# A change to a kernel

A Trainium2 kernel in raw Bass. Each change is traced through the code before it is run; then its result is given, and at the end why.

## The inputs

The reference program's inputs, by name, type and shape:

~~~text
x: float32 [8, 128, 256]
ctx_2048: float32 [8, 128, 256]
L0_xattn_ln1_w: float32 [256]
L0_xattn_ln1_b: float32 [256]
L0_xattn_ln2_w: float32 [256]
L0_xattn_ln2_b: float32 [256]
L0_xattn_maa_x: float32 [256]
L0_xattn_maa_w1: float32 [256, 160]
L0_xattn_maa_w2: float32 [5, 32, 256]
L0_xattn_maa_stack: float32 [5, 256]
L0_xattn_time_decay: float32 [256]
L0_xattn_decay_w1: float32 [256, 64]
L0_xattn_decay_w2: float32 [64, 256]
L0_xattn_faaaa: float32 [32, 8]
L0_xattn_Wr: float32 [256, 256]
L0_xattn_Wk: float32 [256, 256]
L0_xattn_Wv: float32 [256, 256]
L0_xattn_Wg: float32 [256, 256]
L0_xattn_Wo: float32 [256, 256]
L0_xattn_gn_w: float32 [256]
L0_xattn_gn_b: float32 [256]
L0_xattn_ffn_maa_k: float32 [256]
L0_xattn_ffn_maa_r: float32 [256]
L0_xattn_ffn_Wk: float32 [256, 256]
L0_xattn_ffn_Wr: float32 [256, 256]
L0_xattn_ffn_Wv: float32 [256, 256]
L1_xattn_Wqkv0: float32 [3072, 128]
L1_xattn_Wqkv1: float32 [3072, 128]
L1_xattn_Winj0: float32 [3072, 128]
L1_xattn_Winj1: float32 [3072, 128]
L1_xattn_Wo: float32 [128, 1024]
L1_xattn_bo: float32 [128]
L1_xattn_r_w_bias: float32 [16, 64]
~~~

## The kernel

This version passes the check below. Parts that the changes do not touch are left out, as marked.

~~~python
from contextlib import ExitStack
import concourse.bass as bass
from concourse import mybir
F32 = mybir.dt.float32
F32R = mybir.dt.float32r
ALU = mybir.AluOpType
ACT = mybir.ActivationFunctionType
AX = mybir.AxisListType
P = 128
B = 8
T = 128
E = 256
ET = E // P
SD = 8
HT = P // SD
H0 = E // SD
MIX = 5
XM = 32
XD = 64
EPS = 1e-5
NH = 16
DH = 64
NP = NH // 2
HD = NH * DH
SCALE = DH ** -0.5
MIX_ORDER = [1, 0, 2, 3, 4]
SLOT_W, SLOT_K, SLOT_V, SLOT_R, SLOT_G = range(MIX)
MIX_USES = [("mix0", [0, 1]), ("mix1", [2, 3]), ("mix2", [4])]
CONSTS = [("ln1_w", ET), ("ln1_b", ET), ("ln2_w", ET), ("ln2_b", ET), ("maa_x", ET), ("maa", MIX * ET),
# ... lines 30 to 35 left out
NCONST = _n
L0W = ["Wk", "Wr", "Wv", "Wg", "Wo", "fWk", "fWr", "fWv"]
SCHEDULE = {
# ... lines 39 to 47 left out
ORDER = [name for p in range(NP) for phase in ("start", "a", "b", "c")
         for name in SCHEDULE.get((p, phase), [])]
L1_STAGES = ["split", "V00", "V01", "V10", "V11", "Y'", "YT'", "OT'"]
NO_SCRATCH = ["split", "ln1", "xhat", "scan0", "scan1", "scan2", "scan3", "hrstd", "xhat2"]
STEP_USES = [name for name in ORDER if name not in NO_SCRATCH]
L0_USES = [name for name in STEP_USES if name not in L1_STAGES]
SECTIONS = {
# ... lines 55 to 60 left out
LOOP_STEPS = B - 2
START_STEPS = 5
SETUP_STEPS = START_STEPS + 8
def scratch_plan():
    plan, total, of_bank = {}, 0, [0, 0]
    for section, uses in SECTIONS.items():
# ... lines 67 to 76 left out
def rwkv_then_attention(nc, x, ctx_in, consts, state0, l0w, maa_w1, maa_w2, decay_w1, decay_w2,
                        wqkv, winj, wo1, out):
    plan = scratch_plan()
    with ExitStack() as stack:
        def sb(name, shape, dt=F32):
            return stack.enter_context(nc.sbuf_tensor(name, shape, dt))
        def psum(name, shape, dt=F32):
            return stack.enter_context(nc.psum_tensor(name, shape, dt))
        def sem(name):
            return stack.enter_context(nc.semaphore(name))
# ... lines 87 to 152 left out
        v_hi = sb("v_hi", [P, ET, NP, 3 * DH], F32R)
        v_lo = sb("v_lo", [P, ET, NP, 3 * DH], F32R)
        nmax = sb("nmax", [P, 2, 2, ET])
        prob = sb("prob", [P, 2, 2, ET, E])
        probT_hi = sb("probT_hi", [P, 2, 2, ET, E], F32R)
        probT_lo = sb("probT_lo", [P, 2, 2, ET, E], F32R)
        wv_in = [prob[:, :, :, :, :].rearrange("p a h i j -> p a (h i j)"),
                 vrep[:, :, :, :].rearrange("p n d x -> p (n d x)")]
        rden = sb("rden", [P, E])
        attnT = sb("attnT", [P, NP, E])
        y_sb = sb("y_sb", [P, E])
        yn = y_sb[:, :].rearrange("p (t n) -> p t n", t=ET)
        st3 = sb("st3", [P, ET, 6])
        mv3 = sb("mv3", [P, ET, 2])
        ve3 = sb("ve3", [P, ET])
        rstd3 = sb("rstd3", [P, ET])
        o_sb = sb("o_sb", [P, E])
        qk_ps = psum("qk_ps", [P, 2, E])
        s_ps = [psum(f"s_ps{h}", [P, ET, E]) for h in range(2)]
        t_ps = [psum(f"t_ps{h}", [P, ET, E]) for h in range(2)]
        o_ps = psum("o_ps", [P, 2, E])
        scr = [psum(f"scr{n}", [P, 512]) for n in range(2)]
        x_in, u_loaded, out_stored = sem("x_in"), sem("u_loaded"), sem("out_stored")
        in_cst, in_mix, in_l0a, in_l0b, in_l1a, in_wv0, in_wv1, in_wo1 = (sem(f"in_{n}") for n in ("cst", "mix", "l0a", "l0b", "l1a", "wv0", "wv1", "wo1"))
        setup = sem("setup")
        w2a_zeroed = sem("w2a_zeroed")
        wv_hi_s, wv_lo_s = sem("wv_hi_s"), sem("wv_lo_s")
        scr_ready = sem("scr_ready")
# ... lines 181 to 197 left out
        qk_hi_s = sem("qk_hi_s")
        qk_s = sem("qk_s")
        zu_hi_s, zu_lo_s = sem("zu_hi_s"), sem("zu_lo_s")
        score_s = sem("score_s")
        max_s = sem("max_s")
        prob_s = sem("prob_s")
        turn_s = sem("turn_s")
        probT_hi_s, probT_s = sem("probT_hi_s"), sem("probT_s")
        pv_s = sem("pv_s")
        rden_s = sem("rden_s")
        attn_s = sem("attn_s")
        y_s = sem("y_s")
        stats3, mean3, eps3, rstd3_s, yn_s = (sem(n) for n in ("stats3", "mean3", "eps3", "rstd3_s", "yn_s"))
        block = stack.enter_context(nc.Block())
        def col(name, n=0):
            return cst[:, COL[name] + n:COL[name] + n + 1]
        def l0_weight(name):
            return l0w_sb[:, L0W.index(name), :, :]
        def use(section, name, b):
            bank, before, bank_before, step, bank_step = plan[section, name]
            if section != "loop":
                return bank, before + 1, bank_before
            return bank, b * step + (before + 1 - step), b * bank_step + (bank_before - bank_step)
        def included(section, name):
            if name in L1_STAGES:
                return section in ("loop", "last") or (section == "first" and not name.endswith("'")) or (
                    section == "tail" and name.endswith("'"))
            return section in ("prologue", "first", "loop")
        def stages(section, slot, phase):
            return [name for name in SCHEDULE.get((slot, phase), []) if included(section, name)]
        def pair_values(v, oh, lt):
            return v[:, lt, 4 * oh:4 * oh + 4, :].rearrange("p n (b d) -> p n b d", b=3)[:, :, 0:3:2, :]
        def spread_v(n):
            t, dh = n // 2, n % 2
            src = v_sb[:, t * P:(t + 1) * P].rearrange("p (h d) -> p d h", d=SD)[:, dh * 4:dh * 4 + 4, :]
            dst = vrep[:, n, :, :].rearrange("p d (h k) -> p d h k", k=SD)
            return dst, src[:, :, :, None].to_broadcast([P, 4, HT, SD])
        def run_steps(eng, step, tail=None):
            step("first", 0)
            with eng.Fori(1, B - 1) as b:
                step("loop", b)
            step("last", B - 1)
            if tail:
                tail()
        @block.sync
        def _(sp):
            sp.dma_start(x_sb[:, :], x[0]).then_inc(x_in, 16)
            sp.dma_start(cst[:, :], consts).then_inc(in_cst, 16)
            sp.dma_start(w1_sb[:, :, :], maa_w1).then_inc(in_mix, 16)
            sp.wait_ge(w2a_zeroed, 1)
            for m in range(4):
                rows = slice(m * XM, (m + 1) * XM)
                sp.dma_start(w2a_sb[rows, m, :], maa_w2[rows, :]).then_inc(in_mix, 16)
            sp.dma_start(w2b_sb[:, :], maa_w2[4 * XM:5 * XM, :]).then_inc(in_mix, 16)
            sp.dma_start(dw1_sb[:, :, :], decay_w1).then_inc(in_l0a, 16)
            sp.dma_start(dw2_sb[:, :], decay_w2).then_inc(in_l0a, 16)
            sp.dma_start(s0_all[:, :, :, :], state0).then_inc(in_cst, 16)
            sp.dma_start(l0w_sb[:, 0:4, :, :], l0w[:, 0:4]).then_inc(in_l0a, 16)
            sp.dma_start(l0w_sb[:, 4:8, :, :], l0w[:, 4:8]).then_inc(in_l0b, 16)
            sp.dma_start(u_in[:, :], ctx_in[0]).then_inc(u_loaded, 16)
            for n, w in enumerate((wqkv, winj)):
                sp.dma_start(wqk_sb[:, n, :, :], w[:, :, 0:2 * HD]).then_inc(in_l1a, 16)
            sp.dma_start(wo1_sb[:, :, :], wo1).then_inc(in_wo1, 16)
            sp.dma_start(wv_in[0], wqkv[:, :, 2 * HD:3 * HD]).then_inc(in_wv0, 16)
            sp.wait_ge(scr_ready, use("prologue", "red", -1)[1])
            sp.dma_start(wv_in[1], winj[:, :, 2 * HD:3 * HD]).then_inc(in_wv1, 16)
            def load_next(section, b):
                bank, _, before = use(section, "wo", b - 1)
                sp.wait_ge(scr_free[bank], before + 1)
                sp.dma_start(x_sb[:, :], x[b + 1]).then_inc(x_in, 16)
                sp.wait_ge(u_s, b + 1)
                sp.dma_start(u_in[:, :], ctx_in[b + 1]).then_inc(u_loaded, 16)
            def store(section, b):
                bank, _, before = use(section, "OT'", b + 1)
                sp.wait_ge(scr_free[bank], before + 1)
                sp.dma_start(out[b], o_sb[:, :]).then_inc(out_stored, 16)
            load_next("prologue", 0)
            load_next("first", 1)
            with sp.Fori(1, B - 2) as b:
                store("loop", b - 1)
                load_next("loop", b + 1)
            store("loop", B - 3)
            store("last", B - 2)
            store("tail", B - 1)
            sp.wait_ge(out_stored, 16 * B)
        @block.gpsimd
        def _(pool):
            done = 0
            def chained(ins):
                nonlocal done
                done += 1
                ins.then_inc(setup, 1)
                pool.wait_ge(setup, done)
            def copy(dst, src, shape):
                ones = one[:, :]
                while len(ones.shape) < len(shape):
                    ones = ones[:, None]
                return pool.tensor_tensor(dst, src, ones.to_broadcast(shape), ALU.mult)
            def rsqrt(var, ve, rstd, n, wait_var, eps_sem, rstd_sem, val):
                pool.wait_ge(wait_var, val)
                pool.tensor_tensor(ve, var, eps_row[:, 0:n], ALU.add).then_inc(eps_sem, 1)
                pool.wait_ge(eps_sem, val)
                pool.tensor_tensor(rstd, ve, minus_half[:, 0:n], ALU.pow).then_inc(rstd_sem, 1)
            def shifted_rows(c):
                n = COL["prev"]
                prev = cst[:, n:n + 2 * B * ET].rearrange("p (r b t) -> p r b t", r=2, b=B)
                pool.tensor_copy(xn[:, :, 0:1], prev[:, 0, bass.ds(c, 1), :].rearrange("p b t -> p t b")).then_inc(prev1_s, 1)
            def shifted_row2(c):
                n = COL["prev"]
                prev = cst[:, n:n + 2 * B * ET].rearrange("p (r b t) -> p r b t", r=2, b=B)
                pool.tensor_copy(xn2[:, :, 0:1], prev[:, 1, bass.ds(c, 1), :].rearrange("p b t -> p t b")).then_inc(prev2_s, 1)
            def first_states(c):
                pool.tensor_copy(states[:, :, :, 0:1],
                                 s0_all[:, bass.ds(c, 1), :, :].rearrange("p b t d -> p t d b")).then_inc(s0_s, 1)
            def mix_add(section, c, n):
                name, slots = MIX_USES[n]
                bank, _, before = use(section, name, c - 1)
                pool.wait_ge(scr_free[bank], before + 1)
                a, z = slots[0], slots[-1] + 1
                xb = xn[:, None, :, 1:T + 1].to_broadcast([P, z - a, ET, T])
                pool.tensor_tensor(x5[:, a:z, :, :], x5[:, a:z, :, :], xb, ALU.add).then_inc(x5_s, 1)
            def spread(c):
                pool.wait_ge(v_s, c + 1)
                for n in range(2, 4):
                    dst, src = spread_v(n)
                    last = copy(dst, src, [P, 4, HT, SD]) if n == 2 else pool.tensor_copy(dst, src)
                    last.then_inc(vrep_s[n], 1)
            def receive(c, n):
                t, dh = n // 2, n % 2
                d = slice(dh * 4, dh * 4 + 4)
                pool.wait_ge(scan_s, 4 * c + n + 1)
                r = kr_sb[:, 1, t:t + 1, :].to_broadcast([P, 4, T])
                pool.tensor_tensor(kv[:, n, :, :], states[:, t, d, 0:T], r, ALU.mult).then_inc(rs_s, 1)
            def stage(section, b, name):
                c = b + 1
                if name == "ln1":
                    rsqrt(mv1[:, 1:2], ve1[:, :], rstd1[:, :], 1, mean1, eps1, rstd1_s, c + 1)
                    shifted_rows(c)
                if name in ("mix0", "mix1", "mix2"):
                    mix_add(section, c, int(name[3]))
                if name == "vg":
                    first_states(c)
                    shifted_row2(c)
                    spread(c)
                if name in ("scan0", "scan1", "scan2", "scan3"):
                    receive(c, int(name[4]))
                if name == "red":
                    pool.wait_ge(gn_s, 7 * c + 7)
                    pool.tensor_tensor(hrstd[:, :], hve[:, :], minus_half[:, :], ALU.pow).then_inc(hrstd_s, 1)
                if name == "wo":
                    rsqrt(mv2[:, 1:2], ve2[:, :], rstd2[:, :], 1, mean2, eps2, rstd2_s, c + 1)
                if name == "split":
                    pool.wait_ge(zu_hi_s, b + 1)
                    for n, src in enumerate((z_sb, u_sb)):
                        last = pool.tensor_tensor(zu_lo[:, n, :], src[:, :], zu_hi[:, n, :], ALU.subtract)
                    last.then_inc(zu_lo_s, 1)
                if name == "YT'":
                    rsqrt(mv3[:, :, 1], ve3[:, :], rstd3[:, :], ET, mean3, eps3, rstd3_s, b)
            def keep_z(section, b):
                if section != "first":
                    pool.wait_ge(y_s, b)
                pool.wait_ge(z_s, b + 1)
                pool.tensor_tensor(zres[:, :], z_sb[:, :], col("bo").to_broadcast([P, E]), ALU.add).then_inc(zres_s, 1)
            def take_u(b):
                pool.wait_ge(proj_s, NP * b)
                pool.wait_ge(u_loaded, 16 * (b + 1))
                copy(u_sb[:, :], u_in[:, :], [P, E]).then_inc(u_s, 1)
            def step(section, b):
                if included(section, "ln1"):
                    stage(section, b, "ln1")
                for p in range(NP):
                    for phase in "abc":
                        for name in stages(section, p, phase):
                            stage(section, b, name)
                    if p == 4:
                        keep_z(section, b)
                    if p == 6 and section != "last":
                        take_u(b + 1)
            chained(pool.memset(carrier[:, :], 0.0))
            chained(pool.memset(minus_half[:, :], -0.5))
            chained(pool.memset(eps_row[:, :], EPS))
# ... lines 379 to 386 left out
                                       base=0, pattern=[[-SD, HT]], channel_multiplier=1))
            chained(pool.affine_select(out=head_ones[:, :], in_=head_ones[:, :], compare_op=ALU.is_ge, fill=0.0,
                                       base=SD - 1, pattern=[[SD, HT]], channel_multiplier=-1))
            chained(pool.memset(select[:, :, :], 0.0))
            chained(pool.tensor_copy(select[:, :, SD], head_ones[:, :]))
            chained(pool.memset(one[:, :], 1.0))
            chained(pool.memset(v_hi[:, :, :, DH:2 * DH].bitcast(F32), 1.0))
            chained(pool.memset(v_lo[:, :, :, DH:2 * DH].bitcast(F32), 0.0))
            for name in ORDER[1:]:
                if included("prologue", name):
                    stage("prologue", -1, name)
                if name == "mix2":
                    pool.wait_ge(u_loaded, 16)
                    pool.tensor_copy(u_sb[:, :], u_in[:, :]).then_inc(u_s, 1)
            pool.wait_ge(wv_lo_s, 2)
            run_steps(pool, step, lambda: stage("tail", B, "YT'"))
        @block.scalar
        def _(act):
            def l0_scratch(section, c, name):
                bank, ready, _ = use(section, name, c - 1)
                act.wait_ge(scr_ready, ready)
                return scr[bank], scr_free[bank]
            def mix_tanh(section, c):
                ps, free = l0_scratch(section, c, "mixin")
                act.activation(xxx[:, :], ps[:, 0:T], ACT.Tanh)
                act.activation(xxx4[:, :], ps[0:XM, T:2 * T], ACT.Tanh).then_inc(free, 1)
            def decay_tanh(section, c):
                ps, free = l0_scratch(section, c, "dec1")
                act.activation(dtanh, ps[0:XD, 0:T], ACT.Tanh).then_inc(free, 1)
            def decay_exp(section, c):
                ps, free = l0_scratch(section, c, "dec2")
                for t in range(ET):
                    last = act.activation(w_sb[:, t, :], ps[:, t * T:(t + 1) * T], ACT.Exp, bias=col("decay", t))
                last.then_inc(free, 1)
                _, _, before = use(section, "dec2", c - 1)
                act.wait_ge(free, before + 1)
                act.activation(w_sb[:, :, :], w_sb[:, :, :], ACT.Exp, scale=-1.0).then_inc(w_s, 1)
            def key_receptance(section, c):
                ps, free = l0_scratch(section, c, "kr")
                act.activation(kr_sb[:, :, :, :], ps[:, :].rearrange("p (a t n) -> p a t n", a=2, t=ET),
                               ACT.Copy).then_inc(free, 1)
            def value_gate(section, c):
                ps, free = l0_scratch(section, c, "vg")
                g = ps[:, E:2 * E].rearrange("p (t n) -> p t n", t=ET)
                act.activation(v_sb[:, :], ps[:, 0:E], ACT.Copy).then_inc(v_s, 1)
                act.activation(g_sb[:, :, :], g, ACT.Copy)
                act.activation(gate[:, :, :], g, ACT.Tanh, scale=0.5).then_inc(free, 1)
                act.wait_ge(v_s, c + 1)
                for n in range(2):
                    dst, src = spread_v(n)
                    act.activation(dst, src, ACT.Copy).then_inc(vrep_s[n], 1)
            def norm_affine(section, c):
                ps, free = l0_scratch(section, c, "attT")
                for t in range(ET):
                    last = act.activation(yT[:, t, :], ps[:, t * T:(t + 1) * T], ACT.Identity,
                                          scale=col("gn_w", t), bias=col("gn_b", t))
                last.then_inc(free, 1)
            def ffn_act(section, c):
                ps, free = l0_scratch(section, c, "kkrr")
                act.activation(krelu[:, :, :], ps[:, 0:E].rearrange("p (t n) -> p t n", t=ET),
                               ACT.Relu)
                act.activation(rtanh[:, :], ps[:, E:2 * E], ACT.Tanh, scale=0.5).then_inc(free, 1)
            def qk_out(g, p):
                par = p % 2
                act.wait_ge(proj_s, NP * g + p + 1)
                act.activation(q_hi[:, par, :], qk_ps[:, 0, :], ACT.Identity, bias=col("q_bias", p))
                act.activation(k_hi[:, par, :], qk_ps[:, 1, :], ACT.Copy, scale=SCALE).then_inc(qk_hi_s, 1)
            def exps(g, p, h):
                par = p % 2
                act.wait_ge(max_s, 16 * g + 2 * p + h + 1)
                for it in range(ET):
                    last = act.activation(prob[:, par, h, it, :], s_ps[h][:, it, :], ACT.Exp,
                                          bias=nmax[:, par, h, it:it + 1])
                last.then_inc(prob_s, 1)
            def turned(b, p):
                for h in range(2):
                    act.wait_ge(turn_s, 16 * b + (2 * p + h + 1))
                    act.activation(probT_hi[:, p % 2, h, :, :], t_ps[h][:, :, :], ACT.Copy).then_inc(probT_hi_s, 1)
            def by_pair(ps):
                return ps[:, :].rearrange("p (n h d) -> p n h d", n=4, h=2)
            def values(section, b, name):
                bank, ready, _ = use(section, name, b)
                act.wait_ge(scr_ready, ready)
                oh, lt = int(name[1]), int(name[2])
                act.activation(pair_values(v_hi, oh, lt), by_pair(scr[bank]), ACT.Copy).then_inc(v_hi_s, 1)
            def stage(section, b, name):
                parts = {"mixin": mix_tanh, "dec1": decay_tanh, "dec2": decay_exp, "kr": key_receptance,
                         "vg": value_gate, "attT": norm_affine, "kkrr": ffn_act}
                if name in parts:
                    parts[name](section, b + 1)
                if name.startswith("V"):
                    values(section, b, name)
                if name == "split":
                    act.wait_ge(z_s, b + 1)
                    act.activation(zu_hi[:, 0, :], z_sb[:, :], ACT.Copy)
                    act.wait_ge(u_s, b + 1)
                    act.activation(zu_hi[:, 1, :], u_sb[:, :], ACT.Copy).then_inc(zu_hi_s, 1)
            def step(section, b):
                if section != "first":
                    turned(b - 1, NP - 1)
                qk_out(b, 0)
                for p in range(NP):
                    exps(b, p, 0)
                    exps(b, p, 1)
                    for name in stages(section, p, "a"):
                        stage(section, b, name)
                    if p < NP - 1:
                        qk_out(b, p + 1)
                    if p > 0:
                        turned(b, p - 1)
                    for name in stages(section, p, "b") + stages(section, p, "c"):
                        stage(section, b, name)
            act.wait_ge(in_cst, 32)
            for name in ORDER:
                if included("prologue", name):
                    stage("prologue", -1, name)
                if name == "vg":
                    act.wait_ge(in_wv0, 16)
                    act.activation(wv_hi[:, 0, :, :], wv_in[0], ACT.Copy).then_inc(wv_hi_s, 1)
                if name == "attT":
                    act.wait_ge(in_wv1, 16)
                    act.activation(wv_hi[:, 1, :, :], wv_in[1], ACT.Copy).then_inc(wv_hi_s, 1)
            act.wait_ge(wv_lo_s, 2)
            run_steps(act, step, lambda: turned(B - 1, NP - 1))
        @block.vector
        def _(dve):
            def wait_apart(s, val):
                dve.wait_ge(s, val)
                dve.tensor_copy(carrier[:, 1:2], carrier[:, 0:1])
            def scratch(section, b, name):
                bank, ready, _ = use(section, name, b)
                dve.wait_ge(scr_ready, ready)
                return scr[bank], scr_free[bank]
            def layer_stats(src, wait, val, st, mv, st_sem, mv_sem, n):
                dve.wait_ge(wait, val)
                dve.bn_stats(st, src).then_inc(st_sem, 1)
                wait_apart(st_sem, n)
                dve.bn_aggr(mv, st).then_inc(mv_sem, 1)
            def normalise(dst, src, mv, rstd, wait, n, ready):
                dve.wait_ge(wait, n)
                dve.tensor_scalar(dst, src, mv[:, 0:1], rstd[:, 0:1], ALU.subtract, ALU.mult).then_inc(ready, 1)
            def shift_in(section, c, name, dst, ln, prev, diff, diff_sem):
                ps, free = scratch(section, c - 1, name)
# ... lines 530 to 533 left out
                dve.wait_ge(prev, c + 1)
                dve.wait_ge(free, use(section, name, c - 1)[2] + 1)
                dve.tensor_tensor(diff[:, :, :], dst[:, :, 0:T], dst[:, :, 1:T + 1], ALU.subtract).then_inc(diff_sem, 1)
                dve.wait_ge(diff_sem, c + 1)
            def mix_in(c):
                for t in range(ET):
                    last = dve.scalar_tensor_tensor(xin[:, t, :], sx[:, t, :], col("maa_x", t), xn[:, t, 1:T + 1],
                                                    ALU.mult, ALU.add)
                last.then_inc(xin_s, 1)
# ... lines 543 to 551 left out
            def bonus_rk(section, c):
                bank, _, before = use(section, "kr", c - 1)
                dve.wait_ge(scr_free[bank], before + 1)
                for t in range(ET):
                    last = dve.scalar_tensor_tensor(bonus[:, t, :], kr_sb[:, 1, t, :], col("bonus", t),
                                                    kr_sb[:, 0, t, :], ALU.mult, ALU.mult)
                last.then_inc(bonus_s, 1)
            def make_gate(section, c):
                bank, _, before = use(section, "vg", c - 1)
                dve.wait_ge(scr_free[bank], before + 1)
                dve.scalar_tensor_tensor(gate[:, :, :], gate[:, :, :], 1.0, g_sb[:, :, :],
                                         ALU.add, ALU.mult).then_inc(gate_s, 1)
            def key_value(section, c, n):
                t, dh = n // 2, n % 2
                ps, free = scratch(section, c - 1, f"vr{n}")
                k = kr_sb[:, 0, t:t + 1, :].to_broadcast([P, 4, T])
                dve.tensor_tensor(kv[:, n, :, :], ps[:, :].rearrange("p (d n) -> p d n", d=4), k,
                                  ALU.mult).then_inc(free, 1)
            def scans(section, c, n):
                t, dh = n // 2, n % 2
# ... lines 572 to 580 left out
            def group_norm(section, c):
# ... lines 582 to 591 left out
                dve.wait_ge(gn_s, n + 3)
                dve.tensor_tensor(bonus_v[:, :], xhat[:, :], xhat[:, :], ALU.mult).then_inc(gn_s, 1)
                dve.wait_ge(gn_s, n + 4)
                dve.tensor_reduce(hsq[:, :], heads(bonus_v[:, :]), AX.X, ALU.add).then_inc(gn_s, 1)
                dve.wait_ge(gn_s, n + 5)
                dve.tensor_scalar(hve[:, :], hsq[:, :], 1.0 / SD, EPS, ALU.mult, ALU.add).then_inc(gn_s, 2)
            def heads(a):
                return a.rearrange("p (h d) -> p h d", d=SD)
            def spread(a):
                return a.rearrange("p (h o) -> p h o", o=1).to_broadcast([P, H0, SD])
            def group_normed(c):
                dve.wait_ge(hrstd_s, c + 1)
                dve.tensor_tensor(heads(att[:, :]), heads(xhat[:, :]), spread(hrstd[:, :]), ALU.mult).then_inc(yhat_s, 1)
            def gated(section, c):
                bank, _, before = use(section, "attT", c - 1)
                dve.wait_ge(scr_free[bank], before + 1)
                dve.scalar_tensor_tensor(ygT, gate[:, :, :], 0.5, yT, ALU.mult,
                                         ALU.mult).then_inc(ygT_s, 1)
            def residual1(section, c):
                ps, free = scratch(section, c - 1, "wo")
                dve.tensor_tensor(x1[:, :], ps[:, 0:E], x_sb[:, :], ALU.add).then_inc(free, 1)
                layer_stats(x1[:, :], free, use(section, "wo", c - 1)[2] + 1, st2[:, :], mv2[:, :], stats2, mean2, c + 1)
            def residual1_normed(c):
                normalise(xhat[:, :], x1[:, :], mv2, rstd2, rstd2_s, c + 1, xhat2_s)
            def ffn_in(section, c):
                shift_in(section, c, "x2T", xn2, "ln2", prev2_s, sx2, sx2_s)
                for dst, name in ((xk, "ffn_k"), (xr, "ffn_r")):
                    for t in range(ET):
                        last = dve.scalar_tensor_tensor(dst[:, t, :], sx2[:, t, :], col(name, t),
                                                        xn2[:, t, 1:T + 1], ALU.mult, ALU.add)
                last.then_inc(xkr_s, 1)
            def ffn_mid(section, c):
                bank, _, before = use(section, "kkrr", c - 1)
                dve.wait_ge(scr_free[bank], before + 1)
                dve.tensor_tensor(krelu[:, :, :], krelu[:, :, :], krelu[:, :, :], ALU.mult).then_inc(ksq_s, 1)
                dve.tensor_scalar(rtanh[:, :], rtanh[:, :], 0.5, 0.5, ALU.mult, ALU.add).then_inc(rsig_s, 1)
            def make_z(section, c):
                ps, free = scratch(section, c - 1, "ffn")
                dve.wait_ge(rsig_s, c + 1)
                dve.tensor_tensor(rtanh[:, :], ps[:, 0:E], rtanh[:, :], ALU.mult).then_inc(free, 1)
                dve.wait_ge(free, use(section, "ffn", c - 1)[2] + 1)
                if section != "prologue":
                    dve.wait_ge(proj_s, NP * c)
                    dve.wait_ge(zres_s, c)
                dve.tensor_tensor(z_sb[:, :], rtanh[:, :], x1[:, :], ALU.add).then_inc(z_s, 1)
            def qk_out(g, p):
                par = p % 2
                dve.wait_ge(qk_hi_s, NP * g + p + 1)
                dve.scalar_tensor_tensor(q_lo[:, par, :], qk_ps[:, 0, :], col("q_bias", p), q_hi[:, par, :], ALU.add,
                                         ALU.subtract)
                dve.scalar_tensor_tensor(k_lo[:, par, :], qk_ps[:, 1, :], SCALE, k_hi[:, par, :], ALU.mult,
                                         ALU.subtract).then_inc(qk_s, 1)
            def maxes(b, p, h):
                dve.wait_ge(score_s, 16 * b + 2 * p + h + 1)
                dve.tensor_reduce(nmax[:, p % 2, h, :], s_ps[h][:, :, :], AX.X, ALU.max, negate=True).then_inc(max_s, 1)
            def turned(b, p):
                for h in range(2):
                    dve.wait_ge(probT_hi_s, 16 * b + (2 * p + h + 1))
                    dve.tensor_tensor(probT_lo[:, p % 2, h, :, :], t_ps[h][:, :, :], probT_hi[:, p % 2, h, :, :],
                                      ALU.subtract).then_inc(probT_s, 1)
            def attended(section, b, p):
                dve.wait_ge(pv_s, NP * b + (p + 1))
                for h in range(2):
                    mine, other = slice(h * DH, (h + 1) * DH), slice((1 - h) * DH, (2 - h) * DH)
                    last = dve.reciprocal(rden[mine, :], o_ps[other, h, :])
                last.then_inc(rden_s, 1)
                dve.wait_ge(rden_s, NP * b + (p + 1))
                if p == 0 and section != "first":
                    dve.wait_ge(scr_ready, use(section, "Y'", b)[1])
                for h in range(2):
                    mine = slice(h * DH, (h + 1) * DH)
                    last = dve.tensor_tensor(attnT[mine, p, :], o_ps[mine, h, :], rden[mine, :], ALU.mult)
                last.then_inc(attn_s, 1)
            def values(section, b, name):
                bank, _, _ = use(section, name, b)
                oh, lt = int(name[1]), int(name[2])
                dve.wait_ge(v_hi_s, 4 * b + (2 * oh + lt + 1))
                ps = scr[bank][:, :].rearrange("p (n h d) -> p n h d", n=4, h=2)
                dve.tensor_tensor(pair_values(v_lo, oh, lt), ps, pair_values(v_hi, oh, lt),
                                  ALU.subtract).then_inc(scr_free[bank], 1)
            def add_z(section, b):
                ps, free = scratch(section, b, "Y'")
                dve.wait_ge(zres_s, b)
                dve.tensor_tensor(y_sb[:, :], ps[:, 0:E], zres[:, :], ALU.add).then_inc(free, 1)
                dve.wait_ge(free, use(section, "Y'", b)[2] + 1)
                dve.tensor_copy(carrier[:, 1:2], carrier[:, 0:1]).then_inc(y_s, 1)
            def finish(section, b):
                ps, free = scratch(section, b, "YT'")
                y = ps[:, 0:E].rearrange("p (t n) -> p t n", t=ET)
                for t in range(ET):
                    last = dve.bn_stats(st3[:, t, :], y[:, t, :])
                    last.then_inc(stats3, 1)
                wait_apart(stats3, 2 * b)
                for t in range(ET):
                    last = dve.bn_aggr(mv3[:, t, :], st3[:, t, :])
                last.then_inc(mean3, 1)
            def finish_normed(section, b):
                bank, _, before = use(section, "YT'", b)
                y = scr[bank][:, 0:E].rearrange("p (t n) -> p t n", t=ET)
                dve.wait_ge(rstd3_s, b)
                for t in range(ET):
                    last = dve.tensor_scalar(yn[:, t, :], y[:, t, :], mv3[:, t, 0:1], rstd3[:, t:t + 1],
                                             ALU.subtract, ALU.mult)
                    last.then_inc(scr_free[bank] if t else yn_s, 1)
            def store_out(section, b):
                ps, free = scratch(section, b, "OT'")
                if section == "tail":
                    dve.wait_ge(out_stored, 16 * (b - 1))
                dve.tensor_copy(o_sb[:, :], ps[:, 0:E]).then_inc(free, 1)
            def stage(section, b, name):
                c = b + 1
                if name == "ln1":
                    layer_stats(x_sb[:, :], x_in, 16 * (c + 1), st1[:, :], mv1[:, :], stats1, mean1, c + 1)
                if name == "xhat":
                    normalise(xhat[:, :], x_sb[:, :], mv1, rstd1, rstd1_s, c + 1, xhat_s)
                if name == "xT":
                    shift_in(section, c, "xT", xn, "ln1", prev1_s, sx, sx_s)
                    mix_in(c)
                if name in ("mix0", "mix1", "mix2"):
                    mixes(section, c, int(name[3]))
                if name == "vg":
                    bonus_rk(section, c)
                    make_gate(section, c)
                if name in ("vr0", "vr1", "vr2", "vr3"):
                    key_value(section, c, int(name[2]))
                if name in ("scan0", "scan1", "scan2", "scan3"):
                    scans(section, c, int(name[4]))
                if name == "red":
                    group_norm(section, c)
                if name == "hrstd":
                    group_normed(c)
                if name == "attT":
                    gated(section, c)
                if name == "wo":
                    residual1(section, c)
                if name == "xhat2":
                    residual1_normed(c)
                if name == "x2T":
                    ffn_in(section, c)
                if name == "kkrr":
                    ffn_mid(section, c)
                if name == "ffn":
                    make_z(section, c)
                if name.startswith("V"):
                    values(section, b, name)
                if name == "Y'":
                    add_z(section, b)
                if name == "YT'":
                    finish(section, b)
                    finish_normed(section, b)
                if name == "OT'":
                    store_out(section, b)
            def step(section, b):
                if included(section, "ln1"):
                    stage(section, b, "ln1")
                if section != "first":
                    turned(b - 1, NP - 1)
                    attended(section, b - 1, NP - 2)
                if included(section, "xhat"):
                    stage(section, b, "xhat")
                qk_out(b, 0)
                if included(section, "xT"):
                    stage(section, b, "xT")
                if section != "first":
                    attended(section, b - 1, NP - 1)
                for p in range(NP):
                    maxes(b, p, 0)
                    maxes(b, p, 1)
                    for name in stages(section, p, "a"):
                        stage(section, b, name)
                    if p < NP - 1:
                        qk_out(b, p + 1)
                    if p > 0:
                        turned(b, p - 1)
                    for name in stages(section, p, "b"):
                        stage(section, b, name)
                    if p > 1:
                        attended(section, b, p - 2)
                    for name in stages(section, p, "c"):
                        stage(section, b, name)
                if section == "loop":
                    dve.wait_ge(out_stored, 16 * b)
            def tail():
                turned(B - 1, NP - 1)
                attended("tail", B - 1, NP - 2)
                attended("tail", B - 1, NP - 1)
                add_z("tail", B)
                finish("tail", B)
                finish_normed("tail", B)
                store_out("tail", B)
            dve.memset(w2a_sb[:, :, :], 0.0).then_inc(w2a_zeroed, 1)
            dve.wait_ge(in_cst, 32)
# ... lines 784 to 793 left out
        def _(pe):
            def read(section, b, name):
                bank, _, before = use(section, name, b)
                pe.wait_ge(scr_free[bank], before + 1)
            def scratch(section, b, name):
                bank, _, before = use(section, name, b)
                if section != "prologue" or before > 0:
                    pe.wait_ge(scr_free[bank], before)
                return scr[bank]
            def tokens_first(ps, weight, src, col0=0):
                for t in range(ET):
                    last = pe.matmul(ps[:, col0:col0 + E], src[:, t, :], weight[:, t, :], start=(t == 0), stop=(t == ET - 1))
                return last
            def channels_first(ps, weight, src, col0=0):
                for f in range(ET):
                    for t in range(ET):
                        last = pe.matmul(ps[:, col0 + f * T:col0 + (f + 1) * T], weight[:, t, f * P:(f + 1) * P],
                                         src[:, t, :], start=(t == 0), stop=(t == ET - 1))
                return last
            def turn(ps, src):
                for t in range(ET):
                    last = pe.transpose(ps[:, t * T:(t + 1) * T], src[:, t * P:(t + 1) * P], ident[:, :])
                return last
            def l0_use(section, c, name):
# ... lines 818 to 892 left out
                else:
                    assert name == "ffn", name
                    pe.wait_ge(ksq_s, c + 1)
                    last = tokens_first(scratch(section, b, name), l0_weight("fWv"), krelu)
                last.then_inc(scr_ready, 1)
            def project(b, p):
                n = NP * b + p
# ... lines 900 to 911 left out
            def values(section, b, name):
                oh, lt = int(name[1]), int(name[2])
                if name == "V00":
                    pe.wait_ge(zu_lo_s, b + 1)
                    if section == "first":
                        pe.wait_ge(wv_lo_s, 2)
                ps = scratch(section, b, name)
                o = slice(oh * (HD // 2), (oh + 1) * (HD // 2))
                terms = [(n, x, w) for n in range(2) for x, w in ((zu_hi, wv_hi), (zu_hi, wv_lo), (zu_lo, wv_hi))]
                for i, (n, x, w) in enumerate(terms):
                    last = pe.matmul(ps[:, :], x[:, n, lt * P:(lt + 1) * P], w[:, n, lt, o], start=(i == 0),
                                     stop=(i == len(terms) - 1))
                last.then_inc(scr_ready, 1)
            def scores(section, b, p):
                pe.wait_ge(qk_s, NP * b + (p + 1))
                for h in range(2):
                    if p > 0 or section != "first":
                        pe.wait_ge(prob_s, 16 * b + (2 * p + h - 1))
                    rows = slice(h * DH, (h + 1) * DH)
                    for it in range(ET):
                        for i, (q, k) in enumerate(((q_hi, k_hi), (q_hi, k_lo), (q_lo, k_hi))):
                            last = pe.matmul(s_ps[h][:, it, :], q[rows, p % 2, it * P:(it + 1) * P], k[rows, p % 2, :],
                                             start=(i == 0), stop=(i == 2))
                    last.then_inc(score_s, 1)
            def turn_probs(first, b, p):
                for h in range(2):
                    pe.wait_ge(prob_s, 16 * b + (2 * p + h + 1))
                    if not first:
                        pe.wait_ge(probT_s, 16 * b + (2 * p + h - 1))
                    for it in range(ET):
                        for jt in range(ET):
                            last = pe.transpose(t_ps[h][:, jt, it * P:(it + 1) * P], prob[:, p % 2, h, it, jt * P:(jt + 1) * P],
                                                ident[:, :])
                    last.then_inc(turn_s, 1)
            def attend(first, b, p):
                if not first:
                    pe.wait_ge(attn_s, NP * b + p)
                for h in range(2):
                    pe.wait_ge(probT_s, 16 * b + (2 * p + h + 1))
                    terms = [(jt, v, pr) for jt in range(ET)
                             for v, pr in ((v_hi, probT_hi), (v_lo, probT_hi), (v_hi, probT_lo))]
                    for i, (jt, v, pr) in enumerate(terms):
                        last = pe.matmul(o_ps[:, h, :], v[:, jt, p, h * DH:(h + 2) * DH], pr[:, p % 2, h, jt, :],
                                         start=(i == 0), stop=(i == len(terms) - 1))
                last.then_inc(pv_s, 1)
            def output(section, b):
                pe.wait_ge(attn_s, NP * b)
                ps = scratch(section, b, "Y'")
                for p in range(NP):
                    last = pe.matmul(ps[:, 0:E], wo1_sb[:, p, :], attnT[:, p, :], start=(p == 0), stop=(p == NP - 1))
                last.then_inc(scr_ready, 1)
            def output_to_rows(section, b):
                pe.wait_ge(y_s, b)
                turn(scratch(section, b, "YT'"), y_sb).then_inc(scr_ready, 1)
            def output_turned(section, b):
                read(section, b, "YT'")
                ps = scratch(section, b, "OT'")
                for t in range(ET):
                    last = pe.transpose(ps[:, t * P:(t + 1) * P], yn[:, t, :], ident[:, :])
                last.then_inc(scr_ready, 1)
            def stage(section, b, name):
                if name in NO_SCRATCH:
                    return
                if name.startswith("V"):
                    values(section, b, name)
                elif name == "Y'":
                    output(section, b)
                elif name == "YT'":
                    output_to_rows(section, b)
                elif name == "OT'":
                    output_turned(section, b)
                else:
                    l0_use(section, b + 1, name)
            def step(section, b):
                if section != "first":
                    turn_probs(False, b - 1, NP - 1)
                    attend(False, b - 1, NP - 2)
                project(b, 0)
                if included(section, "xT"):
                    stage(section, b, "xT")
                if section != "first":
                    attend(False, b - 1, NP - 1)
                for p in range(NP):
                    scores(section, b, p)
                    for name in stages(section, p, "a"):
                        stage(section, b, name)
                    if p < NP - 1:
                        project(b, p + 1)
                    if p > 0:
                        turn_probs(section == "first" and p == 1, b, p - 1)
                    for name in stages(section, p, "b"):
                        stage(section, b, name)
                    if p > 1:
                        attend_values(section, b, p - 2)
                        attend(section == "first" and p == 2, b, p - 2)
                    for name in stages(section, p, "c"):
                        stage(section, b, name)
            def attend_values(section, b, p):
                if p in (0, 4):
                    read(section, b, f"V{p // 4}0")
                    read(section, b, f"V{p // 4}1")
            def tail():
                turn_probs(False, B - 1, NP - 1)
                attend(False, B - 1, NP - 2)
                attend(False, B - 1, NP - 1)
                output("tail", B)
                output_to_rows("tail", B)
                output_turned("tail", B)
# ... lines 1020 to 1034 left out
def kernel(**inputs):
# ... lines 1036 to 1041 left out
    def tiles(v):
        v = v.reshape(-1, ET, P)
        return np.moveaxis(v, 2, 0).reshape(P, -1)
    def rows(w):
        return np.moveaxis(w.reshape(ET, P, -1), 1, 0)
# ... lines 1047 to 1073 left out
    args = [nc.dram_tensor(k, v.shape, mybir.dt.from_np(v.dtype), kind="ExternalInput").ap() for k, v in arrays.items()]
    args.append(nc.dram_tensor("out_z", (B, T, E), F32, kind="ExternalOutput").ap())
# ... lines 1076 to 1079 left out
~~~

## The check

Each version is built for the chip and then run in the instruction-level simulator with its race detector on. The run must end, and the outputs must be finite and agree with the reference within bounds. A version can fail by a data race, a semaphore race, a deadlock, NaN or inf, wrong values, a read of memory that it has not written, or a refusal by the build. The simulator fills memory that was never written with NaN and refuses most reads of bytes that still belong to an earlier tile. The race detector takes semaphore waits and drains, with what follows from them, as order. Queue order serves between TensorE's matmuls and transposes, except in the row-tile case below; on another engine it does not order a compute instruction's write after an earlier compute instruction's read, whatever the distance. It also counts as data races, when nothing orders them, two engines on one PSUM bank and 32-partition quadrant, reads included; two matmuls from different row tiles of one tiling mode into one bank and quadrant; and two Pool instructions in which different Q7 cores both read or both write the same 16 partitions, the cores being counted from each operand's start partition. A wait on an engine's compute instruction covers its earlier compute instructions. Most reads of SBUF or PSUM bytes last written under another tensor's name are refused, padding included.

## Change 1, to the kernel above

~~~diff
--- before.py
+++ after.py
@@ -158,7 +158,8 @@
         probT_lo = sb("probT_lo", [P, 2, 2, ET, E], F32R)
         wv_in = [prob[:, :, :, :, :].rearrange("p a h i j -> p a (h i j)"),
                  vrep[:, :, :, :].rearrange("p n d x -> p (n d x)")]
-        rden = sb("rden", [P, E])
+        psum_row = sb("psum_row", [P, 2, 2, ET])
+        rden = sb("rden", [P, 2, 2, ET])
         attnT = sb("attnT", [P, NP, E])
         y_sb = sb("y_sb", [P, E])
         yn = y_sb[:, :].rearrange("p (t n) -> p t n", t=ET)
@@ -201,6 +202,7 @@
         score_s = sem("score_s")
         max_s = sem("max_s")
         prob_s = sem("prob_s")
+        norm_s = sem("norm_s")
         turn_s = sem("turn_s")
         probT_hi_s, probT_s = sem("probT_hi_s"), sem("probT_s")
         pv_s = sem("pv_s")
@@ -353,6 +355,12 @@
                     last.then_inc(zu_lo_s, 1)
                 if name == "YT'":
                     rsqrt(mv3[:, :, 1], ve3[:, :], rstd3[:, :], ET, mean3, eps3, rstd3_s, b)
+            def normalise(b, p):
+                pool.wait_ge(rden_s, NP * b + (p + 1))
+                for h in range(2):
+                    x = prob[:, p % 2, h, :, :]
+                    r = rden[:, p % 2, h, :].rearrange("p (i o) -> p i o", o=1).to_broadcast([P, ET, E])
+                    pool.tensor_tensor(x, x, r, ALU.mult).then_inc(norm_s, 1)
             def keep_z(section, b):
                 if section != "first":
                     pool.wait_ge(y_s, b)
@@ -369,6 +377,8 @@
                     for phase in "abc":
                         for name in stages(section, p, phase):
                             stage(section, b, name)
+                        if phase == "a":
+                            normalise(b, p)
                     if p == 4:
                         keep_z(section, b)
                     if p == 6 and section != "last":
@@ -390,7 +400,7 @@
             chained(pool.memset(select[:, :, :], 0.0))
             chained(pool.tensor_copy(select[:, :, SD], head_ones[:, :]))
             chained(pool.memset(one[:, :], 1.0))
-            chained(pool.memset(v_hi[:, :, :, DH:2 * DH].bitcast(F32), 1.0))
+            chained(pool.memset(v_hi[:, :, :, DH:2 * DH].bitcast(F32), 0.0))
             chained(pool.memset(v_lo[:, :, :, DH:2 * DH].bitcast(F32), 0.0))
             for name in ORDER[1:]:
                 if included("prologue", name):
@@ -456,12 +466,17 @@
                 act.wait_ge(max_s, 16 * g + 2 * p + h + 1)
                 for it in range(ET):
                     last = act.activation(prob[:, par, h, it, :], s_ps[h][:, it, :], ACT.Exp,
-                                          bias=nmax[:, par, h, it:it + 1])
+                                          bias=nmax[:, par, h, it:it + 1], accum_out=psum_row[:, par, h, it:it + 1])
                 last.then_inc(prob_s, 1)
             def turned(b, p):
                 for h in range(2):
                     act.wait_ge(turn_s, 16 * b + (2 * p + h + 1))
                     act.activation(probT_hi[:, p % 2, h, :, :], t_ps[h][:, :, :], ACT.Copy).then_inc(probT_hi_s, 1)
+            def attended(section, b, p):
+                act.wait_ge(pv_s, NP * b + (p + 1))
+                if p == 0 and section != "first":
+                    act.wait_ge(scr_ready, use(section, "Y'", b)[1])
+                act.activation(attnT[:, p, :], o_ps[:, p % 2, :], ACT.Copy).then_inc(attn_s, 1)
             def by_pair(ps):
                 return ps[:, :].rearrange("p (n h d) -> p n h d", n=4, h=2)
             def values(section, b, name):
@@ -484,7 +499,10 @@
             def step(section, b):
                 if section != "first":
                     turned(b - 1, NP - 1)
+                    attended(section, b - 1, NP - 2)
                 qk_out(b, 0)
+                if section != "first":
+                    attended(section, b - 1, NP - 1)
                 for p in range(NP):
                     exps(b, p, 0)
                     exps(b, p, 1)
@@ -494,7 +512,11 @@
                         qk_out(b, p + 1)
                     if p > 0:
                         turned(b, p - 1)
-                    for name in stages(section, p, "b") + stages(section, p, "c"):
+                    for name in stages(section, p, "b"):
+                        stage(section, b, name)
+                    if p > 1:
+                        attended(section, b, p - 2)
+                    for name in stages(section, p, "c"):
                         stage(section, b, name)
             act.wait_ge(in_cst, 32)
             for name in ORDER:
@@ -507,7 +529,11 @@
                     act.wait_ge(in_wv1, 16)
                     act.activation(wv_hi[:, 1, :, :], wv_in[1], ACT.Copy).then_inc(wv_hi_s, 1)
             act.wait_ge(wv_lo_s, 2)
-            run_steps(act, step, lambda: turned(B - 1, NP - 1))
+            def tail():
+                turned(B - 1, NP - 1)
+                attended("tail", B - 1, NP - 2)
+                attended("tail", B - 1, NP - 1)
+            run_steps(act, step, tail)
         @block.vector
         def _(dve):
             def wait_apart(s, val):
@@ -649,19 +675,9 @@
                     dve.wait_ge(probT_hi_s, 16 * b + (2 * p + h + 1))
                     dve.tensor_tensor(probT_lo[:, p % 2, h, :, :], t_ps[h][:, :, :], probT_hi[:, p % 2, h, :, :],
                                       ALU.subtract).then_inc(probT_s, 1)
-            def attended(section, b, p):
-                dve.wait_ge(pv_s, NP * b + (p + 1))
-                for h in range(2):
-                    mine, other = slice(h * DH, (h + 1) * DH), slice((1 - h) * DH, (2 - h) * DH)
-                    last = dve.reciprocal(rden[mine, :], o_ps[other, h, :])
-                last.then_inc(rden_s, 1)
-                dve.wait_ge(rden_s, NP * b + (p + 1))
-                if p == 0 and section != "first":
-                    dve.wait_ge(scr_ready, use(section, "Y'", b)[1])
-                for h in range(2):
-                    mine = slice(h * DH, (h + 1) * DH)
-                    last = dve.tensor_tensor(attnT[mine, p, :], o_ps[mine, h, :], rden[mine, :], ALU.mult)
-                last.then_inc(attn_s, 1)
+            def sums(b, p):
+                dve.wait_ge(prob_s, 16 * b + (2 * p + 2))
+                dve.reciprocal(rden[:, p % 2, :, :], psum_row[:, p % 2, :, :]).then_inc(rden_s, 1)
             def values(section, b, name):
                 bank, _, _ = use(section, name, b)
                 oh, lt = int(name[1]), int(name[2])
@@ -746,14 +762,11 @@
                     stage(section, b, "ln1")
                 if section != "first":
                     turned(b - 1, NP - 1)
-                    attended(section, b - 1, NP - 2)
                 if included(section, "xhat"):
                     stage(section, b, "xhat")
                 qk_out(b, 0)
                 if included(section, "xT"):
                     stage(section, b, "xT")
-                if section != "first":
-                    attended(section, b - 1, NP - 1)
                 for p in range(NP):
                     maxes(b, p, 0)
                     maxes(b, p, 1)
@@ -761,20 +774,17 @@
                         stage(section, b, name)
                     if p < NP - 1:
                         qk_out(b, p + 1)
+                    sums(b, p)
                     if p > 0:
                         turned(b, p - 1)
                     for name in stages(section, p, "b"):
                         stage(section, b, name)
-                    if p > 1:
-                        attended(section, b, p - 2)
                     for name in stages(section, p, "c"):
                         stage(section, b, name)
                 if section == "loop":
                     dve.wait_ge(out_stored, 16 * b)
             def tail():
                 turned(B - 1, NP - 1)
-                attended("tail", B - 1, NP - 2)
-                attended("tail", B - 1, NP - 1)
                 add_z("tail", B)
                 finish("tail", B)
                 finish_normed("tail", B)
@@ -935,7 +945,7 @@
                     last.then_inc(score_s, 1)
             def turn_probs(first, b, p):
                 for h in range(2):
-                    pe.wait_ge(prob_s, 16 * b + (2 * p + h + 1))
+                    pe.wait_ge(norm_s, 16 * b + (2 * p + h + 1))
                     if not first:
                         pe.wait_ge(probT_s, 16 * b + (2 * p + h - 1))
                     for it in range(ET):
@@ -945,14 +955,13 @@
                     last.then_inc(turn_s, 1)
             def attend(first, b, p):
                 if not first:
-                    pe.wait_ge(attn_s, NP * b + p)
-                for h in range(2):
-                    pe.wait_ge(probT_s, 16 * b + (2 * p + h + 1))
-                    terms = [(jt, v, pr) for jt in range(ET)
-                             for v, pr in ((v_hi, probT_hi), (v_lo, probT_hi), (v_hi, probT_lo))]
-                    for i, (jt, v, pr) in enumerate(terms):
-                        last = pe.matmul(o_ps[:, h, :], v[:, jt, p, h * DH:(h + 2) * DH], pr[:, p % 2, h, jt, :],
-                                         start=(i == 0), stop=(i == len(terms) - 1))
+                    pe.wait_ge(attn_s, NP * b + (p - 1))
+                pe.wait_ge(probT_s, 16 * b + (2 * p + 2))
+                terms = [(h, jt, v, pr) for h in range(2) for jt in range(ET)
+                         for v, pr in ((v_hi, probT_hi), (v_lo, probT_hi), (v_hi, probT_lo))]
+                for i, (h, jt, v, pr) in enumerate(terms):
+                    last = pe.matmul(o_ps[:, p % 2, :], v[:, jt, p, h * DH:(h + 2) * DH], pr[:, p % 2, h, jt, :],
+                                     start=(i == 0), stop=(i == len(terms) - 1))
                 last.then_inc(pv_s, 1)
             def output(section, b):
                 pe.wait_ge(attn_s, NP * b)
@@ -1003,7 +1012,7 @@
                         stage(section, b, name)
                     if p > 1:
                         attend_values(section, b, p - 2)
-                        attend(section == "first" and p == 2, b, p - 2)
+                        attend(section == "first" and p < 4, b, p - 2)
                     for name in stages(section, p, "c"):
                         stage(section, b, name)
             def attend_values(section, b, p):
~~~

### Trace

Step 1. The hunks in order.
- SBUF: `psum_row` [P,2,2,ET] is added, and `rden` shrinks from [P,E] to [P,2,2,ET].
- Semaphore `norm_s` is added.
- Pool: new `normalise(b, p)` scales `prob` in place by `rden`; it is called after phase "a" of each p.
- Pool setup: the middle third of `v_hi` becomes 0.0 instead of 1.0.
- ACT: `exps` gains `accum_out=psum_row[...]`. New `attended` copies `o_ps[:, p % 2, :]` to `attnT` and increments `attn_s`. It is called at step start, at the end of phase b for p > 1, and in a new tail.
- DVE: `attended` and its calls go, and `sums` (reciprocal to `rden`, `rden_s`) is added after `qk_out(b, p + 1)`.
- PE: `turn_probs` waits on `norm_s`. `attend` accumulates both heads into `o_ps[:, p % 2, :]`, waits for `attn_s` at `NP * b + (p - 1)`, and is called with first = `section == "first" and p < 4`.

Step 2. Arithmetic of the new accumulation. For h=0 the stationary slice is columns 0:128, that is [v of head 0 | 0]. For h=1 it is 64:192, [0 | v of head 1]. `pair_values` writes thirds 0 and 2 only (`0:3:2`), and both middle thirds are memset to 0. Summing 12 matmuls gives head 0 in rows 0-63 and head 1 in rows 64-127, the layout that `attnT[:, p, :]` had. `start=(i == 0)` and `stop=(i == 11)` form one group. Values are sound here.

Step 3. Row sums. `prob[:, par, h, it, :]` has query rows on partitions and keys on the free axis, so `accum_out` of [P,1] is the softmax denominator. `sums` waits `prob_s >= 16b + 2p + 2`, which is both heads of pair p; for b=0, p=0 that is 2. The first read of `psum_row` thus follows its four writes, and `rden` is then written before Pool's `pool.wait_ge(rden_s, NP * b + (p + 1))`. Operands of `reciprocal` and of the Pool multiply are all SBUF, so Pool does not touch PSUM.

Step 4. Can slots of parity p be overwritten too early?
- `psum_row`: `exps(p+2)` waits on `max_s` from `maxes(p+2)`, which comes after `sums(p)` on DVE. That wait covers the earlier DVE read.
- `rden`: DVE `sums(p+2)` follows DVE `turned(p)` of iteration p+1. That one waited `probT_hi_s`, ACT waited `turn_s`, and PE waited `norm_s` for pair p, so Pool's reads are finished.
- `prob`: `exps(p+2)` follows ACT `turned(p)` with its `turn_s` wait, which is behind both PE's reads and Pool's writes.
All three hold, by those chains.

Step 5. Waits lost with DVE `attended`. DVE used to hold `pv_s` before rewriting `probT_lo`. Now DVE `turned(p)` waits `probT_hi_s` for pair p. ACT issues that in iteration p+1, after `attended(section, b, p - 2)` of iteration p, with `act.wait_ge(pv_s, NP * b + (p - 1))` for pair p-2. The PE reads of `probT_lo` for p-2 are therefore behind it. `probT_hi` is protected on ACT by the same wait. `attnT` row 0 is still guarded by `scr_ready` of "Y'" when b > 0, now on ACT; rows 1-7 come after it.

Step 6. Liveness. Pool's `normalise(b,p)` needs DVE `sums(p)`, which needs `exps(p)` and stands before DVE's `turned(p-1)`. That `turned` needs `norm_s` of p-1, already issued by Pool. At p=6 `take_u(b + 1)` needs `proj_s >= 8(b+1)`, given by `project(b, 7)` in PE iteration 6 before `turn_probs(5)`. ACT `attended(b-1, 7)` stands after `qk_out(b, 0)`, and PE's `attend(b-1, 7)` stands after `project(b, 0)`, which matches. No cycle shows in printed lines. The waits inside `project` and the SCHEDULE table are left out.

Step 7. The accumulator in PSUM. `o_ps = psum("o_ps", [P, 2, E])` is 2 x 256 x 4 = 2048 bytes per partition, one whole bank. Its halves [:, 0, :] and [:, 1, :] are different bytes in the same bank, on all four quadrants. Before, PE entered the bank for pair p only after `attn_s >= NP*b + p`, when pair p-1 was fully read. Now the wait is for NP*b + (p-1), which is pairs 0 to p-2. Does something else keep PE's write of pair p apart from ACT's read of pair p-1?

Step 8. The last trip, whose lines are all printed. In the tail, b=7.
- PE: `turn_probs(False, 7, 7)`, `attend(False, 7, 6)`, `attend(False, 7, 7)`.
- ACT: `turned(7, 7)`, `attended("tail", 7, 6)`, `attended("tail", 7, 7)`.
`attend(7, 7)` waits `attn_s >= 56 + 6 = 62`, given by pair 5's copy (56+5+1). It also waits `probT_s >= 112 + 16 = 128`, from DVE `turned(7, 7)`. DVE waited `probT_hi_s` 128, from ACT `turned(7, 7)`. ACT issues `attended` for pair 6 after that instruction, so no wait of PE includes it. ACT reads `o_ps[:, 0, :]` once `pv_s` reaches 63, while PE may write `o_ps[:, 1, :]`. Nothing on ACT delays PE, and nothing on PE waits for 63 in `attn_s`. The pair of accesses is unordered.

Step 9. The earliest trip. In section "first", b=0, PE calls `attend(True, 0, 0)` in iteration 2 and `attend(True, 0, 1)` in iteration 3, neither with an `attn_s` wait. ACT reads half 0 in `attended("first", 0, 0)` at the end of phase b of its iteration 2. PE, before `attend(0, 1)`, has `scores(0, 3)`, with `prob_s >= 5, 6` (pair 2, exps at the top of ACT iteration 2) and `qk_s >= 4`. The latter comes from DVE `qk_out(0, 3)`, which waits `qk_hi_s` from ACT `qk_out(0, 3)`, also before the `attended` call. `turn_probs(0, 2)` waits `norm_s` 5 and 6 and `probT_s` 3 and 4, pairs 2 and 1, whose ACT parts are `exps(0, 2)` and `turned(0, 1)` in iteration 2, before `attended`. So these do not order it either. A scratch stage or `project` in the left-out lines could order this particular trip by chance, but the tail of step 8 has none.

Step 10. Does different-half addressing excuse it? The Trainium skill's page "PSUM — Partial Sum Buffer" says that two engines on one bank and 32-partition quadrant collide even at disjoint columns, a TensorE write against a ScalarE read included, and that guarding must be by bank and quadrant. The check counts it as a data race. The two-slot scheme in `o_ps[:, p % 2, :]` is thus double-buffering inside one bank. The has-written clear by `start` is harmless, as the other half's group is already complete.

Step 11. Weighing. Arithmetic, the new SBUF buffers, the moved waits and liveness hold up on the printed lines. The certain fault is the relaxed `attn_s` wait in `attend`, which leaves ACT's read of pair p-1 and PE's write of pair p unordered in one PSUM bank. It is met as early as section "first" unless a hidden wait intervenes, and in the tail regardless. The forecast is a data race on `o_ps`.

Verdict before the run: it fails with a data race (chance of passing: 3 in 100).

### Result

The version failed with a data race.

~~~text
PsumBankConflict: PSUM bank conflict (core 0): PE WRITE(o_ps) and the earlier Activation READ(o_ps) both use PSUM bank 5, partitions 0-31, and nothing orders them: the earlier instruction is Activation instruction #68 and engine PE is only synchronized with Activation instructions through #67.
Prior Instruction I-539 : ACT Activation wait:S[pv_s]>=2 out=[dt.float32@attnT_set+256:[[2048, 128], [1, 256]]] in=[dt.float32@o_ps_set+256:[[512, 128], [1, 256]], 0, 1, 0] func=ActivationFunctionType.Copy  update:S[attn_s]++1
Current Instruction I-2323 :  PE Matmult wait:S[probT_s]>=6 out=[dt.float32@o_ps_set:[[512, 128], [1, 256]]] in=[dt.float32r@probT_hi_set:[[2048, 128], [1, 256]], dt.float32r@v_hi_set+384:[[3072, 128], [1, 128]]] start_tensor_calc=True stop_tensor_calc=False tile_size=(128, 128) tile_position=(0, 0) 
~~~

## Trying a fix

Steps 7 to 9 found this fault. I-539 is `attended` for pair 1 (`pv_s`>=2, `o_ps`+256); I-2323 is `attend(False, 0, 2)` (`probT_s`>=6), whose relaxed wait needs only `attn_s`>=1. All eight banks are taken, so the wait and first-trip flag must cover pair p-1.

~~~diff
--- before.py
+++ after.py
@@ -956,5 +956,5 @@
             def attend(first, b, p):
                 if not first:
-                    pe.wait_ge(attn_s, NP * b + (p - 1))
+                    pe.wait_ge(attn_s, NP * b + p)
                 pe.wait_ge(probT_s, 16 * b + (2 * p + 2))
                 terms = [(h, jt, v, pr) for h in range(2) for jt in range(ET)
@@ -1013,5 +1013,5 @@
                     if p > 1:
                         attend_values(section, b, p - 2)
-                        attend(section == "first" and p < 4, b, p - 2)
+                        attend(section == "first" and p == 2, b, p - 2)
                     for name in stages(section, p, "c"):
                         stage(section, b, name)
~~~

Every write of pair p now follows ACT's copy of pair p-1; only the very first pair, with nothing before it, goes unguarded. ACT issues that copy one iteration earlier, or before `qk_out(b, 0)` at a step's start, so no cycle appears, the tail included. The remaining risk is a fault hidden so far: an ordering that the removed DVE waits gave to left-out lines, or values. The printed chains look complete. Chance of passing: 86 in 100.

The patched version passed the check.

The pass confirms that the full `attn_s` wait suffices in the simulator; the patched version was not run on a chip. The patch cures the fault and gives up the overlap of pair p's matmuls with pair p-1's copy, so the second half of `o_ps` buys nothing. The forecast's "or before `qk_out(b, 0)`" misses one case: for pair 0 of a later step, the previous copy, pair 7's, comes after `qk_out(b, 0)`. No other place needs mending.

## Why change 1 failed

The deciding rule, in the check and in the Trainium skill's PSUM page, is that order is owed per bank and quadrant, disjoint columns included. The starting kernel waited `attn_s` at `NP * b + p`, after all of DVE's reads of pair p-1. A chip would be harmed if the accesses overlapped: that page measures error 1004 and wrong read data for TensorE-write against ScalarE-read.

The trace in hindsight. Steps 7 and 8 decided it, and the tail counts of step 8 hold when recounted. Step 9 left pair 1's write against pair 0's read open to unseen lines; the run reported the next trip instead. That suggests that left-out lines order the earlier one. Step 6's liveness rested partly on the left-out `project` waits and SCHEDULE. The patched version keeps the new sums, Pool scaling and ACT copies, and its pass supports steps 2 to 6 in the simulator.

To carry over. When a change double-buffers a PSUM tensor and relaxes the wait for its reader by one turn, add up the slot bytes. If both slots lie in one 2 KiB bank on the same quadrants, the writer still needs the previous slot's read finished.
